# A change to a kernel

A Trainium2 kernel in raw Bass. Each change is traced through the code before it is run; then its result is given, and at the end why.

## The inputs

From the reference program:

~~~python
kernel_name = 'mk_adj_ffn_d1_adj_r2_5c47db'
~~~

The reference program's inputs, by name, type and shape:

~~~text
x: float32 [2048, 256]
adj: int32 [2048, 2048]
nodemask: int32 [2048]
L0_gnn_h_target: float32 [2048, 256]
L0_gnn_ln1_scale: float32 [256]
L0_gnn_ln1_bias: float32 [256]
L0_gnn_Wq: float32 [256, 256]
L0_gnn_bq: float32 [256]
L0_gnn_Wk: float32 [256, 256]
L0_gnn_bk: float32 [256]
L0_gnn_Wv: float32 [256, 256]
L0_gnn_bv: float32 [256]
L0_gnn_Wo: float32 [256, 256]
L0_gnn_bo: float32 [256]
L0_gnn_ln2_scale: float32 [256]
L0_gnn_ln2_bias: float32 [256]
L0_gnn_W1: float32 [256, 1024]
L0_gnn_W2: float32 [1024, 256]
L0_ffn_gate_w: float32 [8, 256]
L0_ffn_w1: float32 [8, 1024, 256]
L0_ffn_b1: float32 [8, 1024]
L0_ffn_w2: float32 [8, 256, 1024]
L0_ffn_b2: float32 [8, 256]
~~~

## The kernel

This version passes the check below. Parts that the changes do not touch are left out, as marked.

~~~python
from contextlib import ExitStack
import concourse.bass as bass
from concourse import mybir
ALU = mybir.AluOpType
ACT = mybir.ActivationFunctionType
AX = mybir.AxisListType
F32 = mybir.dt.float32
F32R = mybir.dt.float32r
BF16 = mybir.dt.bfloat16
F16 = mybir.dt.float16
I32 = mybir.dt.int32
U32 = mybir.dt.uint32
P = 128
EPS = 1e-5
NO_EDGE = -(2.0**100)
WSCALE = 64.0
def at_least(eng, sem, value):
    if not isinstance(value, int) or value > 0:
        eng.wait_ge(sem, value)
def graph_attention_and_experts(nc, x, adj, adjT, nodemask, h_target, ln1_scale, ln1_bias, Wq, bq, Wk, bk, Wv, bv,
                                Wo, bo, ln2_scale, ln2_bias, W1, W2, gate_wT, w1T, b1, w2T, b2, out, stop=9):
    T, D = x.shape
    NT = T // P
    DC = D // P
    H = 8
    HD = D // H
# ... lines 27 to 29 left out
    GT = 4
    NG = NT // GT
    QSCALE = float(HD) ** -0.5
    KR = 3 * HD
    F = W1.shape[1]
    FC = F // P
    E, _, HE = w1T.shape
    HC = HE // P
    ctx = ExitStack()
    with ctx:
        def sem(name):
            return ctx.enter_context(nc.semaphore(name))
# ... lines 42 to 51 left out
        ps = ctx.enter_context(nc.psum_tensor("ps", [P, 8, 512], F32))
        ident = sb("ident", [P, P], F32)
        identb = sb("identb", [P, P], BF16)
        m01 = sb("m01", [P, NT], F32)
        minus_half = sb("minus_half", [P, NT], F32)
# ... lines 57 to 64 left out
        ctx.enter_context(ph12)
        v_all = sb("v_all", [P, NT, H, 2, HD], F32, ph12)
        x_in = sem("x_in")
        h_in = sem("h_in")
        small_in = sem("small_in")
        w_in = sem("w_in")
        stat_step = sem("stat_step")
# ... lines 72 to 77 stand in the diff
        hs_ready = sem("hs_ready")
        ht_ready = sem("ht_ready")
        tr_ready = sem("tr_ready")
        tr_copied = sem("tr_copied")
        kq_ready = sem("kq_ready")
        kq_high = sem("kq_high")
        kq_split = sem("kq_split")
        v_ready = sem("v_ready")
        v_ones = sem("v_ones")
        v_stored = sem("v_stored")
        kq_out = [sem("kq_out0"), sem("kq_out1")]
        ht_out = sem("ht_out")
        wq_scaled = sem("wq_scaled")
        pool_step = sem("pool_step")
        with ph1:
            def s1(name, shape, dt):
                return sb(name, shape, dt, ph1)
            xs = s1("xs", [P, NT, D], F32)
            hh = s1("hh", [P, NT, D], F32)
            sT = s1("sT", [P, 2, DC, GT * P], F32)
            kq_hi = s1("kq_hi", [P, 2, 512], F32R)
            kq_lo = s1("kq_lo", [P, 2, 512], F32R)
            wqkv = s1("wqkv", [P, 3, DC, D], F32)
            ln_s = s1("ln_s", [P, D], F32)
            ln_b = s1("ln_b", [P, D], F32)
            bv_b = s1("bv_b", [P, D], F32)
            bkq = s1("bkq", [P, 2, DC], F32)
            nm_i = s1("nm_i", [P, NT], I32)
            stats = s1("stats", [P, 3, NT, 6], F32)
            mean = s1("mean", [P, 3, NT], F32)
            var = s1("var", [P, 3, NT], F32)
            rstd = s1("rstd", [P, 3, NT], F32)
            tmp = s1("tmp", [P, 4, NT], F32)
            block = nc.Block()
            with block:
                @block.sync
                def _(sp):
                    sp.dma_start(xs[:, :, :], x.rearrange("(i p) d -> p i d", p=P)).then_inc(x_in, 16)
                    sp.dma_start(hh[:, :, :], h_target.rearrange("(i p) d -> p i d", p=P)).then_inc(h_in, 16)
                    sp.dma_start(ln_s[:, :], ln1_scale.partition_broadcast(P)).then_inc(small_in, 16)
                    sp.dma_start(ln_b[:, :], ln1_bias.partition_broadcast(P)).then_inc(small_in, 16)
                    sp.dma_start(nm_i[:, :], nodemask.rearrange("(i p) -> p i", p=P),
                                 allow_slow_non_contiguous=True).then_inc(small_in, 16)
                    sp.dma_start(bv_b[:, :], bv.partition_broadcast(P)).then_inc(small_in, 16)
                    for n, w in enumerate((Wk, Wq, Wv)):
                        sp.dma_start(wqkv[:, n, :, :], w.rearrange("(c p) n -> p c n", p=P)).then_inc(w_in, 16)
                    for n, w in enumerate((bk, bq)):
                        sp.dma_start(bkq[:, n, :], w.rearrange("(c p) -> p c", p=P),
                                     allow_slow_non_contiguous=True).then_inc(w_in, 16)
                    for n, stack in enumerate((k_stack, q_stack)):
                        with sp.Fori(0, NG) as g:
                            for c in range(DC):
                                sp.wait_ge(kq_split, n * NG * DC + DC * g + c + 1)
                                for r, part in enumerate((kq_hi, kq_lo, kq_hi) if n == 0 else (kq_hi, kq_hi, kq_lo)):
                                    sp.dma_start(stack[4 * c:4 * c + 4, r, :, bass.ds(g * 512, 512)],
                                                 part[:, c, :].bitcast(F32))\
                                        .then_inc(kq_out[c], 16)
                    sp.wait_ge(ht_ready, NT)
                    sp.dma_start(ht_rows.rearrange("(i p) d -> p i d", p=P), hh[:, :, :]).then_inc(ht_out, 16)
                    sp.wait_ge(ht_out, 16)
                    for c in range(DC):
                        sp.wait_ge(kq_out[c], 2 * NG * 3 * 16)
                @block.gpsimd
                def _(pool):
                    pool.memset(minus_half[:, :], -0.5).then_inc(const_ready, 1)
                    pool.memset(v_all[:, :, :, 1, :], 1.0).then_inc(v_ones, 1)
                    pool.memset(ident[:, :], 0.0).then_inc(pool_step, 1)
                    pool.memset(identb[:, :], 0.0).then_inc(pool_step, 1)
                    pool.wait_ge(pool_step, 2)
                    for m in (ident, identb):
# ... lines 148 to 161 stand in the diff
                    def then(ins):
                        steps[0] += 1
                        ins.then_inc(stat_step, 1)
                        dve.wait_ge(stat_step, steps[0])
                    def moments(n):
                        e, o = stats[:, n, :, 1], stats[:, n, :, 4]
                        dve.tensor_tensor(tmp[:, 0, :], e, o, ALU.add)
                        dve.tensor_tensor(tmp[:, 1, :], e, o, ALU.subtract)
                        then(dve.tensor_tensor(tmp[:, 2, :], stats[:, n, :, 2], stats[:, n, :, 5], ALU.add))
                        dve.tensor_scalar(mean[:, n, :], tmp[:, 0, :], 0.5, None, ALU.mult)
                        then(dve.tensor_tensor(tmp[:, 3, :], tmp[:, 1, :], tmp[:, 1, :], ALU.mult))
# ... lines 173 to 216 stand in the diff
                            dve.wait_ge(kq_high, k + 1)
                            dve.scalar_tensor_tensor(out=kq_lo[:, c, :], in0=ps[:, 2 + c, :], scalar=bkq[:, n, c:c + 1],
                                                     in1=kq_hi[:, c, :].bitcast(F32), op0=ALU.add, op1=ALU.subtract)\
                                .then_inc(kq_split, 1)
                    with dve.Fori(0, NG) as g:
                        split_low(0, g)
                        for i in range(GT):
                            dve.wait_ge(v_ready, GT * g + i + 1)
                            dve.tensor_tensor(v_all[:, GT * g + i, :, 0, :],
# ... lines 226 to 295 stand in the diff
        UPT = T // 512
        maxima_scores = sem("maxima_scores")
        maxima_read = sem("maxima_read")
        negmax_ready = sem("negmax_ready")
        negmax_turned = sem("negmax_turned")
        shift_high = sem("shift_high")
        shift_split = sem("shift_split")
# ... lines 303 to 315 left out
        ones_ready = sem("ones_ready")
        ph2 = ExitStack()
        with ph2:
            def s2(name, shape, dt):
                return sb(name, shape, dt, ph2)
            ks = s2("ks", [KR + 2, H, T], F32R)
            qs = s2("qs", [KR + 2, 4, TB], F32R)
            maskA = s2("maskA", [P, TPB, T], BF16)
            maskB = s2("maskB", [P, 2, NT, TB], BF16)
# ... lines 325 to 340 left out
            block = nc.Block()
            with block:
                @block.sync
                def _(sp):
                    def load_q(n, b, h):
                        sp.dma_start(qs[0:KR, h % 4, :].bitcast(F32), q_rows[h, :, bass.ds(b * TB, TB)])\
# ... lines 347 to 349 left out
                    def load_adjB(b, h):
                        sp.dma_start(adjB[:, h % 2, :, :], adjT_t[:, 2 * h:2 * h + 2, bass.ds(b * TB, TB)])\
                            .then_inc(adjB_in[h % 2], 16)
                    def store_shift(n, h):
                        sp.wait_ge(shift_split, n + 1)
                        for r, rows in enumerate((shift_hi, shift_lo)):
                            sp.dma_start(qs[KR + r:KR + r + 1, h % 4, :].bitcast(F32), rows[:, h % 2, :].bitcast(F32))\
                                .then_inc(shift_rows[h % 4], 16)
                    def store_context(n, b, h):
                        wait_apart(sp, context_summed, n + 2)
                        at = bass.ds(b * TB, TB)
# ... lines 361 to 363 left out
                    sp.dma_start(ks[0:KR, 0, :].bitcast(F32), k_rows[0, :, :]).then_inc(k_in[0], 16)
                    for a in range(2):
                        load_adjA(a, a)
                    for h in range(1, 3):
                        load_q(h, 0, h)
                        sp.dma_start(ks[0:KR, h, :].bitcast(F32), k_rows[h, :, :]).then_inc(k_in[h], 16)
# ... lines 370 to 378 left out
                    for h in range(3, H):
                        sp.dma_start(ks[0:KR, h, :].bitcast(F32), k_rows[h, :, :]).then_inc(k_in[h], 16)
                    with sp.Fori(0, NB) as b:
# ... lines 382 to 395 left out
                            if h == H - 1:
                                store_context(n, b, h)
                    for i in range(2):
                        sp.wait_ge(context_out[i], 16 + 32 * NB * H // 2)
                    for i in range(4):
                        sp.wait_ge(q_in[i], 16 * (NB * H // 4 + (1 if i < 3 else 0)))
                        sp.wait_ge(shift_rows[i], 32 * (NB * H // 4 + (1 if i == 0 else 0)))
# ... lines 403 to 411 stand in the diff
                        dve.memset(credit[:, 3 + i:4 + i], 0.0).then_inc(context_out[i], 16)
                    def mask_a(b, a):
                        dve.wait_ge(adjA_in[a % 2], 16 * (b * (TPB // 2) + a // 2 + 1))
                        dve.tensor_scalar(maskA[:, a, :], adjA[:, a % 2, :], 0.0, NO_EDGE, ALU.is_equal, ALU.mult)\
                            .then_inc(maskA_ready, 1)
                    def mask_b(b, h):
                        dve.wait_ge(adjB_in[h % 2], 16 * (b * (H // 2) + h // 2 + 1))
                        dve.tensor_scalar(maskB[:, b % 2, 2 * h:2 * h + 2, :], adjB[:, h % 2, :, :], 0.0, NO_EDGE,
                                          ALU.is_equal, ALU.mult).then_inc(maskB_ready, 1)
                    def turned_shift(n, par):
# ... lines 422 to 425 left out
                        dve.tensor_tensor(shift_lo[:, par, :], turned, shift_hi[:, par, :].bitcast(F32),
                                          ALU.subtract).then_inc(shift_split, 1)
                    def add_halves(n, b, h):
                        dve.wait_ge(context_out[h % 2], 16 + 32 * (b * (H // 2) + h // 2))
                        dve.wait_ge(part_ready, n + 1)
                        dve.tensor_tensor(total[:, h % 2, :], ps[0:2 * HD, 6 + h % 2, :], part[:, :], ALU.add)\
                            .then_inc(context_summed, 1)
                    def maxima(n, par, beside):
                        for u in range(UNITS):
                            a, k = u // UPT, u % UPT
                            wait_apart(dve, maxima_scores, UNITS * n + u + 1)
                            dve.tensor_tensor_reduce(masked[:, k, :], ps[:, u % 2, :],
                                                     maskA[:, a, k * 512:(k + 1) * 512],
                                                     1.0, NO_EDGE, ALU.add, ALU.max,
# ... lines 440 to 469 left out
                    with dve.Fori(0, NB) as b:
                        for h in range(H):
                            step(b * H + h, b, h)
                @block.scalar
                def _(act):
                    def copy_half(n, h):
                        act.wait_ge(context_added, 8 * n + 10)
                        act.wait_ge(context_summed, n + 1)
                        act.activation(part[:, :], ps[2 * HD:4 * HD, 6 + h % 2, :], ACT.Copy).then_inc(part_ready, 1)
                    act.wait_ge(ones_ready, 1)
                    act.activation(credit[0:2, 5:6], ks[KR:KR + 2, 0, 0:1].bitcast(F32), ACT.Copy)\
                        .then_inc(weights_ready, 1)
                    with act.Fori(0, NB) as b:
                        for h in range(H):
                            n = b * H + h
                            for j in range(8):
                                act.wait_ge(scores_ready, 8 * n + j + 1)
                                act.wait_ge(context_added, 8 * n + j + 1)
                                act.activation(weights[:, j % 2, :, :], ps[:, 2 + 2 * (j % 2):4 + 2 * (j % 2), :],
                                               ACT.Exp).then_inc(weights_ready, 1)
                                if j == 0 and h:
                                    copy_half(n - 1, h - 1)
                            if h == H - 1:
                                copy_half(n, h)
                @block.tensor
                def _(pe):
                    def piece(n, b, h, u):
# ... lines 497 to 500 left out
                        at_least(pe, maxima_read, UNITS * n + u - 1)
                        pe.matmul(ps[:, u % 2, :], qs[0:KR, h % 4, a * P:(a + 1) * P],
                                  ks[0:KR, h, k * 512:(k + 1) * 512], start=True, stop=True)\
# ... lines 504 to 509 left out
                    def key_scores(n, b, h, j):
# ... lines 511 to 514 left out
                        at_least(pe, weights_ready, 8 * n + j)
                        for i in range(2):
                            bank = ps[:, 2 + 2 * (j % 2) + i, :]
                            pe.matmul(bank, ks[:, h, (2 * j + i) * P:(2 * j + i + 1) * P], qs[:, h % 4, :],
                                      start=True, stop=False)
                            mm = pe.matmul(bank, identb[:, :], maskB[:, b % 2, 2 * j + i, :], start=False, stop=True)
                        mm.then_inc(scores_ready, 1)
                    def add_context(n, h, j):
                        pe.wait_ge(weights_ready, 8 * n + j + 2)
                        for i in range(2):
                            mm = pe.matmul(ps[2 * i * HD:2 * (i + 1) * HD, 6 + h % 2, :],
                                           v_all[:, 2 * j + i, h, :, :].rearrange("p t d -> p (t d)"),
# ... lines 527 to 540 stand in the diff
                            n = b * H + h
                            b1_, h1 = (b, h + 1) if h + 1 < H else (b + 1, 0)
                            b2_, h2 = (b, h + 2) if h + 2 < H else (b + 1, h + 2 - H)
                            for j in range(8):
                                piece(n + 2, b2_, h2, 2 * j)
                                if j < 7:
                                    key_scores(n, b, h, j + 1)
                                else:
# ... lines 549 to 559 left out
        ROW = 272
# ... lines 561 to 588 left out
        def stage_high(act, s, n):
            act.wait_ge(wst_in[n], 16 * s + 16)
            act.activation(wall[:, s, n, 0, :], wst[:, n, :], ACT.Copy, scale=WSCALE).then_inc(wst_high[n], 1)
        def stage_low(dve, s, n):
            dve.wait_ge(wst_high[n], s + 1)
            dve.scalar_tensor_tensor(out=wall[:, s, n, 1, :], in0=wst[:, n, :], scalar=WSCALE,
                                     in1=wall[:, s, n, 0, :], op0=ALU.mult, op1=ALU.subtract)\
# ... lines 596 to 599 left out
        with ph3:
# ... lines 601 to 627 left out
            rows = s3("rows", [P, TPB, ROW], F32)
# ... lines 629 to 648 left out
            tokens = s3("tokens", [P, NT], F32)
# ... lines 650 to 702 left out
            block = nc.Block()
            with block:
                @block.sync
                def _(sp):
                    def load_inv(b):
                        for h in range(H):
                            at = h % (H // DC) * HD
                            sp.dma_start(rT[at:at + HD, h // (H // DC), :],
                                         inv_sums[h, bass.ds(b * TB, TB)].partition_broadcast(HD)).then_inc(inv_in, 16)
# ... lines 712 to 716 left out
                    def load_h(b, p):
                        sp.dma_start(htb[:, p, :, :], ht_rows[bass.ds(b * TB, TB), :]
                                     .rearrange("(a p) d -> p a d", p=P)).then_inc(h3_in[p], 16)
                    def load_x(b, p):
                        sp.dma_start(xb[:, p, :, :], x[bass.ds(b * TB, TB), :]
# ... lines 722 to 730 left out
                    for n, w in enumerate((W1, W2)):
# ... lines 732 to 738 left out
                    def load_context(b, at):
                        wait_apart(sp, attn_ready, TPB * b)
                        sp.dma_start(cT[:, :, :], ctx_cols[:, bass.ds(at * TB, TB)]
                                     .rearrange("(c p) t -> p c t", p=P)).then_inc(ctx_in, 16)
                        load_inv(at)
                    def store_x1(b, bb, p):
                        sp.wait_ge(x1_ready, TPB * (b + 1) + 1)
                        load_h((b + 2) % NB, p)
                        sp.dma_start(sum_rows[bass.ds(b * TB, TB), :].rearrange("(a p) d -> p a d", p=P),
# ... lines 748 to 752 left out
                    with sp.Fori(0, NB // 2) as bb:
# ... lines 754 to 763 left out
                    for e in range(E):
                        r = sp.value_load(counts[0:1, 0, e:e + 1], min_val=0, max_val=T)
                        sp.dma_start(expert_rows[bass.ds(r + e * REGION, P), :], pad[:, :]).then_inc(pads_out, 16)
# ... lines 767 to 773 left out
                @block.gpsimd
                def _(pool):
                    pool.memset(pad[:, :], 0.0).then_inc(c3_step, 1)
                    pool.wait_ge(c3_step, 1)
                    pool.iota(pad[:, D + E:D + E + 1], pattern=[[0, 1]], base=T, channel_multiplier=1,
                              allow_small_or_imprecise_dtypes=True).then_inc(c3_ready, 1)
                    pool.iota(tokens[:, :], pattern=[[P, NT]], base=0, channel_multiplier=1,
# ... lines 781 to 788 left out
                    pool.memset(rows[:, :, D + E:ROW], 0.0).then_inc(c3_ready, 1)
# ... lines 790 to 794 left out
                    def inverse_root(k, b):
                        pool.wait_ge(var3[k], b + 1)
                        pool.tensor_tensor(mo3[:, k, 7, :], mo3[:, k, 6, :], minus_half[:, 0:TPB], ALU.pow)\
                            .then_inc(rstd3[k], 1)
# ... lines 799 to 807 left out
                    def scale_context(b):
                        pool.wait_ge(ctx_in, 16 * b + 16)
                        pool.wait_ge(inv_in, 16 * H * (b + 1))
                        pool.tensor_tensor(cT[:, :, :], cT[:, :, :], rT[:, :, :], ALU.mult).then_inc(ctx_scaled, 1)
# ... lines 812 to 824 left out
                    pool.wait_ge(scattered, 16 * (TOPK * NT + 1))
                @block.vector
                def _(dve):
# ... lines 828 to 843 left out
                    def moments(k, mark, settle):
# ... lines 845 to 855 left out
                        dve.scalar_tensor_tensor(out=m[:, 6, :], in0=m[:, 2, :], scalar=1.0 / D, in1=m[:, 5, :],
                                                 op0=ALU.mult, op1=ALU.add).then_inc(var3[k], 1)
# ... lines 858 to 874 left out
                    def second_norm(b, p, at):
# ... lines 876 to 883 left out
                        for a in range(TPB):
                            dve.tensor_tensor(u3[:, a, :], u3[:, a, :], s2_b[:, :], ALU.mult).then_inc(h2_scaled, 1)
                        dve.wait_ge(h2_scaled, TPB * b + TPB)
                        for a in range(TPB):
                            dve.scalar_tensor_tensor(out=htb[:, p, a, :], in0=sh2_b[:, :],
                                                     scalar=m01[:, bass.ds(at + a, 1)], in1=u3[:, a, :],
                                                     op0=ALU.mult, op1=ALU.add).then_inc(h2_ready, 1)
# ... lines 891 to 918 left out
                    def expert_rows_of(b, p):
                        dve.wait_ge(rstd3[1], b + 1)
                        dve.wait_ge(scattered, 16 * TOPK * TPB * b + 16)
                        for a in range(TPB):
                            dve.tensor_scalar(rows[:, a, 0:D], xb[:, p, a, :], mo3[:, 1, 3, a:a + 1],
                                              mo3[:, 1, 7, a:a + 1], ALU.subtract, ALU.mult).then_inc(xn_ready, 1)
# ... lines 925 to 953 left out
                    def send(b):
# ... lines 955 to 968 left out
                        dve.tensor_copy(rows[:, :, D + E], tokens[:, bass.ds(b * TPB, TPB)]).then_inc(rows_ready, 1)
# ... lines 970 to 1038 left out
                    def then(ins):
                        steps[0] += 1
                        ins.then_inc(link_e, 1)
                        dve.wait_ge(link_e, steps[0])
# ... lines 1043 to 1067 left out
                def _(act):
                    def high_turned(b, p):
                        for c in range(DC):
                            act.wait_ge(h2T_ready, DC * b + c + 1)
                            act.activation(hT[:, p, 0, c, :], ps[:, 2 + c, :], ACT.Copy).then_inc(h2T_high, 1)
                    def hidden_high(b, f):
                        act.wait_ge(g_split, FC * b + f + 1)
                        act.wait_ge(up_ready, FC * b + f + 1)
                        act.activation(g32[:, f % 2, :], ps[:, f % 2, :], ACT.Gelu_apprx_tanh,
                                       scale=1.0 / WSCALE).then_inc(gelu_ready, 1)
                        act.wait_ge(gelu_ready, FC * b + f + 1)
                        act.wait_ge(down_done, FC * b + f + 1)
                        act.activation(gT[:, 0, f % 2, :], g32[:, f % 2, :], ACT.Copy).then_inc(g_high, 1)
                    def copy_xnT(b):
                        act.wait_ge(xnT_ready, b + 1)
                        act.activation(xnT[:, :, :], ps[:, 2:4, :], ACT.Copy).then_inc(xnT_copied, 1)
                    def gap_exponential(b):
                        act.wait_ge(gap_ready, b + 1)
                        act.activation(gap[:, 1, :], gap[:, 0, :], ACT.Exp).then_inc(gap_exp, 1)
                    for n in range(2):
                        stage_high(act, 0, n)
                    high_turned(0, 0)
                    with act.Fori(0, NB // 2) as bb:
                        for p in range(2):
                            b = 2 * bb + p
                            for f in range(FC):
                                hidden_high(b, f)
                                if f in (1, 3, 5):
                                    stage_high(act, *beside(p, f // 2, bb))
                                if p and f == 4:
                                    copy_xnT(b - 1)
                                if p and f == 7:
                                    gap_exponential(b - 1)
                            high_turned(b + 1, 1 - p)
                        copy_xnT(b)
                        gap_exponential(b)
                @block.tensor
                def _(pe):
                    def attention_out(b):
                        pe.wait_ge(ctx_scaled, b + 1)
                        for a in range(TPB):
                            for c in range(DC):
                                mm = pe.matmul(ps[:, 2 + a // 2, a % 2 * D:(a % 2 + 1) * D],
                                               cT[:, c, a * P:(a + 1) * P], wo[:, c, :],
                                               start=(c == 0), stop=(c == DC - 1))
                            mm.then_inc(attn_ready, 1)
                    def turn_h2(b, p):
                        pe.wait_ge(h2_ready, TPB * b + TPB)
                        for c in range(DC):
                            for a in range(TPB):
                                mm = pe.transpose(ps[:, 2 + c, a * P:(a + 1) * P], htb[:, p, a, c * P:(c + 1) * P],
                                                  ident[:, :])
                            mm.then_inc(h2T_ready, 1)
                    def hidden(b, p, f):
                        if f >= 2:
                            pe.wait_ge(gelu_ready, FC * b + f - 1)
                        for n, (w, h) in enumerate(((0, 0), (0, 1), (1, 0))):
                            for c in range(DC):
                                mm = pe.matmul(ps[:, f % 2, :], up(0, w, c, f), hT[:, p, h, c, :],
                                               start=(n == 0 and c == 0), stop=(n == 2 and c == DC - 1))
                        mm.then_inc(up_ready, 1)
                    def back(b, f):
# ... lines 1130 to 1132 left out
                        for a in range(TPB):
                            for n, (g, w) in enumerate(((0, 0), (0, 1), (1, 0))):
                                mm = pe.matmul(ps[:, 4 + a, 0:D], gT[:, g, f % 2, a * P:(a + 1) * P], down(0, w, f),
                                               start=(f == 0 and n == 0), stop=(f == FC - 1 and n == 2))
                        mm.then_inc(down_done, 1)
                    def turn_xn(b):
                        pe.wait_ge(xn_ready, TPB * b + TPB)
                        for c in range(DC):
                            for a in range(TPB):
                                mm = pe.transpose(ps[:, 2 + c, a * P:(a + 1) * P], rows[:, a, c * P:(c + 1) * P],
                                                  ident[:, :])
                        mm.then_inc(xnT_ready, 1)
                    def gates(b):
                        pe.wait_ge(xnT_copied, b + 1)
                        for a in range(TPB):
                            for c in range(DC):
                                mm = pe.matmul(ps[:, 2, a * E:(a + 1) * E], xnT[:, c, a * P:(a + 1) * P],
                                               gw[:, c, :], start=(c == 0), stop=(c == DC - 1))
                        mm.then_inc(gates_ready, 1)
                    def ranks(b):
# ... lines 1153 to 1157 left out
                        for k in range(TPB):
                            mm = pe.matmul(ps[:, 3, TPB * E:(TPB + 1) * E], onesb[:, :], member[:, k, :],
                                           start=(k == 0), stop=(k == TPB - 1))
                        mm.then_inc(rank_ready, 1)
# ... lines 1162 to 1205 left out
        with ph4:
# ... lines 1207 to 1235 left out
            block = nc.Block()
            with block:
                @block.sync
                def _(sp):
                    for q in range(2):
                        sp.dma_start(xr[:, q, :], expert_rows[bass.ds(first_row(sp, q), P), :]).then_inc(row_in[q], 16)
                    for s in LATE:
                        for n in range(2):
                            load_stage(sp, s, n)
                    with sp.Fori(0, NBLK // 2) as jj:
                        for q in range(2):
                            j = 2 * jj + q
                            sp.wait_ge(xT_ready, j + 1)
                            sp.wait_ge(meta_ready, j + 1)
                            sp.dma_start(xr[:, q, :], expert_rows[bass.ds(first_row(sp, j + 2), P), :])\
                                .then_inc(row_in[q], 16)
                    for q in range(2):
                        sp.wait_ge(added[q], 16 * (NBLK // 2 + 1))
                    sp.dma_start(out[:, :], sum_rows[0:T, :]).then_inc(out_done, 16)
                    sp.wait_ge(out_done, 16)
                    for q in range(2):
                        sp.wait_ge(row_in[q], 16 * (NBLK // 2 + 1))
                @block.gpsimd
                def _(pool):
                    for i in range(2):
                        pool.dma_start(sum_rows[T + i * (P // 2):T + (i + 1) * (P // 2), :],
                                       pad[i * (P // 2):(i + 1) * (P // 2), 0:D]).then_inc(added[i], 16)
                    with pool.Fori(0, NBLK // 2) as jj:
                        for q in range(2):
                            j = 2 * jj + q
                            pool.wait_ge(y_step, 2 * j + 2)
                            pool.wait_ge(y_ready, j + 3)
                            wait_apart(pool, added[1 - q], 16 * (jj + 1 + q))
                            pool.indirect_dma_start(
                                out=sum_rows[:, :], in_=y4[:, q, :], in_offset=None,
                                out_offset=bass.IndirectOffsetOnAxis(ap=ids[:, q, :], axis=0),
                                bounds_check=T + P - 1, compute_op=ALU.add).then_inc(added[q], 16)
                @block.vector
                def _(dve):
# ... lines 1275 to 1315 left out
                def _(act):
                    def high_rows(j, q):
                        act.wait_ge(xT_ready, j + 1)
                        act.activation(xT[:, q, 0, :], ps[:, 6 + q, 0:D], ACT.Copy).then_inc(xT_high, 1)
                    def middle(j, q):
                        e = expert(act, j)
                        for m in range(HC):
                            if m % 4 == 0:
                                act.wait_ge(mid_ready, 2 * j + m // 4 + 1)
                            act.activation(g4[:, q, m * P:(m + 1) * P],
                                           ps[:, 2 * q + m // 4, m % 4 * P:(m % 4 + 1) * P], ACT.Gelu,
                                           bias=b1s[:, e, m:m + 1], scale=1.0 / WSCALE).then_inc(mid_gelu, 1)
                        act.wait_ge(mid_gelu, HC * j + HC)
                        act.activation(gT4[:, 0, q, :], g4[:, q, :], ACT.Copy).then_inc(mid_high, 1)
                    for n in range(2):
                        stage_high(act, LATE[0], n)
                    act.wait_ge(c_in, 32)
                    for q in range(2):
                        high_rows(q, q)
                    middle(0, 0)
                    for n in range(2):
                        stage_high(act, LATE[1], n)
                    with act.Fori(0, NBLK // 2) as jj:
                        for q in range(2):
                            j = 2 * jj + q
                            high_rows(j + 2, q)
                            middle(j + 1, 1 - q)
                @block.tensor
                def _(pe):
                    def turn_rows(j, q, loads):
                        pe.wait_ge(row_in[q], loads)
                        for c in range(DC):
                            mm = pe.transpose(ps[:, 6 + q, c * P:(c + 1) * P], xr[:, q, c * P:(c + 1) * P],
                                              ident[:, :])
                        mm.then_inc(xT_ready, 1)
                    def first_half(j, q, e):
# ... lines 1352 to 1355 left out
                        for m in range(HC):
                            for c in range(DC):
                                for n, (w, x_) in enumerate(((0, 0), (0, 1), (1, 0))):
                                    mm = pe.matmul(ps[:, 2 * q + m // 4, m % 4 * P:(m % 4 + 1) * P],
                                                   up(s, w, c, m), xT[:, q, x_, c * P:(c + 1) * P],
                                                   start=(n == 0 and c == 0), stop=(n == 2 and c == DC - 1))
                            if m % 4 == 3:
                                mm.then_inc(mid_ready, 1)
                    def second_half(j, q, e):
# ... lines 1365 to 1367 left out
                        for m in range(HC):
                            for n, (g, w) in enumerate(((0, 0), (0, 1), (1, 0))):
                                mm = pe.matmul(ps[:, 4 + q, 0:D], gT4[:, g, q, m * P:(m + 1) * P], down(s, w, m),
                                               start=(m == 0 and n == 0), stop=(m == HC - 1 and n == 2))
                        mm.then_inc(end_ready, 1)
# ... lines 1373 to 1411 left out
~~~

## The check

Each version is built for the chip and then run in the instruction-level simulator with its race detector on. The run must end, and the outputs must be finite and agree with the reference within bounds. A version can fail by a data race, a semaphore race, a deadlock, NaN or inf, wrong values, a read of memory that it has not written, or a refusal by the build. The simulator fills memory that was never written with NaN and refuses most reads of bytes that still belong to an earlier tile. The race detector takes semaphore waits and drains, with what follows from them, as order. Queue order serves between TensorE's matmuls and transposes, except in the row-tile case below; on another engine it does not order a compute instruction's write after an earlier compute instruction's read, whatever the distance. It also counts as data races, when nothing orders them, two engines on one PSUM bank and 32-partition quadrant, reads included; two matmuls from different row tiles of one tiling mode into one bank and quadrant; and two Pool instructions in which different Q7 cores both read or both write the same 16 partitions, the cores being counted from each operand's start partition. A wait on an engine's compute instruction covers its earlier compute instructions. Most reads of SBUF or PSUM bytes last written under another tensor's name are refused, padding included.

## Change 1, to the kernel above

~~~diff
--- before.py
+++ after.py
@@ -72,6 +72,7 @@
         var_ready = sem("var_ready")
         rstd_ready = sem("rstd_ready")
         dve_step = sem("dve_step")
+        xn_ready1 = sem("xn_ready1")
         xn_scaled = sem("xn_scaled")
         hn_ready = sem("hn_ready")
         hn_scaled = sem("hn_scaled")
@@ -148,14 +149,20 @@
                         pool.affine_select(out=m[:, :], in_=m[:, :], compare_op=ALU.not_equal, fill=1.0, base=0,
                                            pattern=[[-1, P]], channel_multiplier=1).then_inc(const_ready, 1)
                     pool.wait_ge(const_ready, 1)
-                    for n in range(3):
-                        pool.wait_ge(var_ready, n + 1)
+                    def inverse_root(n, turn):
+                        pool.wait_ge(var_ready, turn)
                         pool.tensor_tensor(rstd[:, n, :], var[:, n, :], minus_half[:, :], ALU.pow)\
                             .then_inc(rstd_ready, 1)
+                    def scale_rows(rows, normalised, scaled):
+                        with pool.Fori(0, NT) as i:
+                            pool.wait_ge(normalised, i + 1)
+                            pool.tensor_tensor(rows[:, i, :], rows[:, i, :], ln_s[:, :], ALU.mult).then_inc(scaled, 1)
+                    inverse_root(0, 1)
+                    inverse_root(2, 2)
                     pool.wait_ge(small_in, 64)
-                    with pool.Fori(0, NT) as i:
-                        pool.wait_ge(hn_ready, i + 1)
-                        pool.tensor_tensor(hh[:, i, :], hh[:, i, :], ln_s[:, :], ALU.mult).then_inc(hn_scaled, 1)
+                    scale_rows(xs, xn_ready1, xn_scaled)
+                    inverse_root(1, 3)
+                    scale_rows(hh, hn_ready, hn_scaled)
                 @block.vector
                 def _(dve):
                     steps = [0]
@@ -173,44 +180,46 @@
                         then(dve.tensor_scalar(tmp[:, 3, :], tmp[:, 3, :], 0.25, EPS, ALU.mult, ALU.add))
                         dve.scalar_tensor_tensor(out=var[:, n, :], in0=tmp[:, 2, :], scalar=1.0 / D, in1=tmp[:, 3, :],
                                                  op0=ALU.mult, op1=ALU.add).then_inc(var_ready, 1)
-                    for n, (src, arrived) in enumerate(((xs, x_in), (hh, h_in))):
-                        dve.wait_ge(arrived, 16)
+                    def tile_stats(n, src, done):
                         with dve.Fori(0, NT) as i:
                             dve.bn_stats(stats[:, n, i, :], src[:, i, :]).then_inc(dve_step, 1)
-                        dve.wait_ge(dve_step, NT * (n + 1))
+                        dve.wait_ge(dve_step, done)
                         moments(n)
-                        if n == 0:
-                            dve.wait_ge(small_in, 64)
-                            then(dve.tensor_scalar(m01[:, :], nm_i[:, :], 1.0, None, ALU.is_equal))
-                            dve.wait_ge(w_in, 16 * 5)
-                            dve.tensor_scalar(wqkv[:, 1, :, :], wqkv[:, 1, :, :], QSCALE, None, ALU.mult)\
-                                .then_inc(wq_scaled, 1)
-                            dve.tensor_scalar(bkq[:, 1, :], bkq[:, 1, :], QSCALE, None, ALU.mult)\
-                                .then_inc(wq_scaled, 1)
+                    def normalise(n, rows, done):
+                        with dve.Fori(0, NT) as i:
+                            dve.tensor_scalar(rows[:, i, :], rows[:, i, :], mean[:, n, bass.ds(i, 1)],
+                                              rstd[:, n, bass.ds(i, 1)], ALU.subtract, ALU.mult).then_inc(done, 1)
+                    def shift(rows, scaled, done):
+                        with dve.Fori(0, NT) as i:
+                            dve.wait_ge(scaled, i + 1)
+                            dve.scalar_tensor_tensor(out=rows[:, i, :], in0=ln_b[:, :], scalar=m01[:, bass.ds(i, 1)],
+                                                     in1=rows[:, i, :], op0=ALU.mult, op1=ALU.add).then_inc(done, 1)
+                    dve.wait_ge(x_in, 16)
+                    tile_stats(0, xs, NT)
+                    dve.wait_ge(small_in, 64)
+                    then(dve.tensor_scalar(m01[:, :], nm_i[:, :], 1.0, None, ALU.is_equal))
                     dve.wait_ge(rstd_ready, 1)
                     with dve.Fori(0, NT) as i:
                         dve.tensor_scalar(xs[:, i, :], xs[:, i, :], mean[:, 0, bass.ds(i, 1)], rstd[:, 0, bass.ds(i, 1)],
                                           ALU.subtract, ALU.mult).then_inc(dve_step, 1)
-                        dve.wait_ge(dve_step, 2 * NT + 2 * i + 1)
+                        dve.wait_ge(dve_step, NT + 2 * i + 1)
                         dve.bn_stats(stats[:, 2, i, :], xs[:, i, :]).then_inc(dve_step, 1)
-                    dve.wait_ge(dve_step, 4 * NT)
+                    dve.wait_ge(dve_step, 3 * NT)
                     moments(2)
+                    dve.wait_ge(w_in, 16 * 5)
+                    dve.tensor_scalar(wqkv[:, 1, :, :], wqkv[:, 1, :, :], QSCALE, None, ALU.mult)\
+                        .then_inc(wq_scaled, 1)
+                    dve.tensor_scalar(bkq[:, 1, :], bkq[:, 1, :], QSCALE, None, ALU.mult)\
+                        .then_inc(wq_scaled, 1)
                     dve.wait_ge(rstd_ready, 2)
+                    then(dve.tensor_tensor(rstd[:, 2, :], rstd[:, 2, :], m01[:, :], ALU.mult))
+                    normalise(2, xs, xn_ready1)
+                    dve.wait_ge(h_in, 16)
+                    tile_stats(1, hh, 4 * NT)
+                    shift(xs, xn_scaled, hs_ready)
+                    dve.wait_ge(rstd_ready, 3)
                     then(dve.tensor_tensor(rstd[:, 1, :], rstd[:, 1, :], m01[:, :], ALU.mult))
-                    with dve.Fori(0, NT) as i:
-                        dve.tensor_scalar(hh[:, i, :], hh[:, i, :], mean[:, 1, bass.ds(i, 1)], rstd[:, 1, bass.ds(i, 1)],
-                                          ALU.subtract, ALU.mult).then_inc(hn_ready, 1)
-                    dve.wait_ge(rstd_ready, 3)
-                    then(dve.tensor_tensor(rstd[:, 2, :], rstd[:, 2, :], m01[:, :], ALU.mult))
-                    base = 4 * NT
-                    with dve.Fori(0, NT) as i:
-                        dve.tensor_scalar(xs[:, i, :], xs[:, i, :], mean[:, 2, bass.ds(i, 1)], rstd[:, 2, bass.ds(i, 1)],
-                                          ALU.subtract, ALU.mult).then_inc(dve_step, 1)
-                        dve.wait_ge(dve_step, base + 2 * i + 1)
-                        dve.tensor_tensor(xs[:, i, :], xs[:, i, :], ln_s[:, :], ALU.mult).then_inc(dve_step, 1)
-                        dve.wait_ge(dve_step, base + 2 * i + 2)
-                        dve.scalar_tensor_tensor(out=xs[:, i, :], in0=ln_b[:, :], scalar=m01[:, bass.ds(i, 1)],
-                                                 in1=xs[:, i, :], op0=ALU.mult, op1=ALU.add).then_inc(hs_ready, 1)
+                    normalise(1, hh, hn_ready)
                     def split_low(n, g):
                         for c in range(DC):
                             k = n * NG * DC + DC * g + c
@@ -226,70 +235,67 @@
                                               ps[:, 4 + i, 0:D].rearrange("p (h d) -> p h d", d=HD),
                                               bv_b[:, :].rearrange("p (h d) -> p h d", d=HD), ALU.add)\
                                 .then_inc(v_stored, 1)
-                    with dve.Fori(0, NT) as i:
-                        dve.wait_ge(hn_scaled, i + 1)
-                        dve.scalar_tensor_tensor(out=hh[:, i, :], in0=ln_b[:, :], scalar=m01[:, bass.ds(i, 1)],
-                                                 in1=hh[:, i, :], op0=ALU.mult, op1=ALU.add).then_inc(ht_ready, 1)
+                    shift(hh, hn_scaled, ht_ready)
                     with dve.Fori(0, NG) as g:
                         split_low(1, g)
                 @block.scalar
                 def _(act):
                     act.wait_ge(w_in, 16 * 5)
-                    for n in range(2):
-                        if n:
+                    def copy_turned(k):
+                        act.wait_ge(tr_ready, k + 1)
+                        act.activation(sT[:, k % 2, :, :], ps[:, 0:2, :], ACT.Copy).then_inc(tr_copied, 1)
+                    copy_turned(0)
+                    for k in range(2 * NG):
+                        n = k // NG
+                        if k == NG:
                             act.wait_ge(wq_scaled, 2)
-                        for g in range(NG):
-                            k = n * NG + g
-                            act.wait_ge(tr_ready, k + 1)
-                            act.activation(sT[:, n, :, :], ps[:, 0:2, :], ACT.Copy).then_inc(tr_copied, 1)
-                            for c in range(DC):
-                                act.wait_ge(kq_ready, DC * k + c + 1)
-                                at_least(act, kq_out[c], 48 * k)
-                                act.activation(kq_hi[:, c, :], ps[:, 2 + c, :], ACT.Identity, bias=bkq[:, n, c:c + 1])\
-                                    .then_inc(kq_high, 1)
+                        if k + 1 < 2 * NG:
+                            copy_turned(k + 1)
+                        for c in range(DC):
+                            act.wait_ge(kq_ready, DC * k + c + 1)
+                            at_least(act, kq_out[c], 48 * k)
+                            act.activation(kq_hi[:, c, :], ps[:, 2 + c, :], ACT.Identity, bias=bkq[:, n, c:c + 1])\
+                                .then_inc(kq_high, 1)
                 @block.tensor
                 def _(pe):
                     pe.wait_ge(const_ready, 3)
                     pe.wait_ge(w_in, 16 * 5)
-                    def turn(src, ready, n, g, first):
-                        k = n * NG + g
+                    def turn(k):
+                        n, g = k // NG, k % NG
+                        src, ready = ((xs, hs_ready), (hh, ht_ready))[n]
+                        at_least(pe, tr_copied, k)
                         for i in range(GT):
                             pe.wait_ge(ready, GT * g + i + 1)
-                            if i == 0 and not first:
-                                pe.wait_ge(tr_copied, k)
                             for c in range(DC):
                                 mm = pe.transpose(ps[:, c, i * P:(i + 1) * P],
                                                   src[:, GT * g + i, c * P:(c + 1) * P], ident[:, :])
                         mm.then_inc(tr_ready, 1)
+                    def project(k):
+                        for c in range(DC):
+                            at_least(pe, kq_split, DC * (k - 1) + c + 1 if k else 0)
+                            for j in range(DC):
+                                mm = pe.matmul(ps[:, 2 + c, :], wqkv[:, k // NG, j, c * P:(c + 1) * P],
+                                               sT[:, k % 2, j, :], start=(j == 0), stop=(j == DC - 1))
+                            mm.then_inc(kq_ready, 1)
+                    def values(g):
+                        for i in range(GT):
+                            at_least(pe, v_stored, GT * (g - 1) + i + 1 if g else 0)
+                            for j in range(DC):
+                                mm = pe.matmul(ps[:, 4 + i, 0:D], sT[:, g % 2, j, i * P:(i + 1) * P],
+                                               wqkv[:, 2, j, :], start=(j == 0), stop=(j == DC - 1))
+                            mm.then_inc(v_ready, 1)
+                    turn(0)
+                    for k in range(2 * NG):
+                        if k == NG:
+                            pe.wait_ge(wq_scaled, 2)
                         pe.wait_ge(tr_copied, k + 1)
-                    def project(n, g, first):
-                        k = n * NG + g
-                        for c in range(DC):
-                            if not first:
-                                pe.wait_ge(kq_split, DC * (k - 1) + c + 1)
-                            for j in range(DC):
-                                mm = pe.matmul(ps[:, 2 + c, :], wqkv[:, n, j, c * P:(c + 1) * P], sT[:, n, j, :],
-                                               start=(j == 0), stop=(j == DC - 1))
-                            mm.then_inc(kq_ready, 1)
-                    def values(g, first):
-                        for i in range(GT):
-                            if not first:
-                                pe.wait_ge(v_stored, GT * (g - 1) + i + 1)
-                            for j in range(DC):
-                                mm = pe.matmul(ps[:, 4 + i, 0:D], sT[:, 0, j, i * P:(i + 1) * P], wqkv[:, 2, j, :],
-                                               start=(j == 0), stop=(j == DC - 1))
-                            mm.then_inc(v_ready, 1)
-                    turn(xs, hs_ready, 0, 0, True)
-                    project(0, 0, True)
-                    values(0, True)
-                    for g in range(1, NG):
-                        turn(xs, hs_ready, 0, g, False)
-                        project(0, g, False)
-                        values(g, False)
-                    pe.wait_ge(wq_scaled, 2)
-                    for g in range(NG):
-                        turn(hh, ht_ready, 1, g, False)
-                        project(1, g, False)
+                        if k + 1 < NG:
+                            turn(k + 1)
+                        project(k)
+                        if k < NG:
+                            values(k)
+                        if NG <= k + 1 < 2 * NG:
+                            turn(k + 1)
         if stop == 1:
             return
         UNITS = TPB * T // 512
@@ -403,9 +409,11 @@
                     for i in range(2):
                         sp.wait_ge(adjA_in[i], 16 * (NB + 1) * TPB // 2)
                         sp.wait_ge(adjB_in[i], 16 * (NB + 1) * H // 2)
+                @block.gpsimd
+                def _(pool):
+                    pool.memset(ks[KR:KR + 2, :, :].bitcast(F32), 1.0).then_inc(ones_ready, 1)
                 @block.vector
                 def _(dve):
-                    dve.memset(ks[KR:KR + 2, :, :].bitcast(F32), 1.0).then_inc(ones_ready, 1)
                     dve.memset(credit[:, 0:1], 0.0).then_inc(context_summed, 1)
                     for i in range(2):
                         dve.memset(credit[:, 1 + i:2 + i], 0.0).then_inc(context_added, 1)
@@ -527,14 +535,14 @@
                                            weights[:, j % 2, i, :],
                                            start=(j == 0), stop=(j == 7), tile_position=(0, 2 * i * HD))
                         mm.then_inc(context_added, 1)
-                    pe.wait_ge(ones_ready, 1)
-                    pe.wait_ge(v_ones, 1)
                     for u in range(UNITS):
                         piece(0, 0, 0, u)
                     pe.wait_ge(negmax_ready, TPB)
                     pe.transpose(ps[0:TPB, 6, 0:P], negmax[:, 0, :], ident[:, :]).then_inc(negmax_turned, 1)
                     for u in range(UNITS):
                         piece(1, 0, 1, u)
+                    pe.wait_ge(ones_ready, 1)
+                    pe.wait_ge(v_ones, 1)
                     key_scores(0, 0, 0, 0)
                     with pe.Fori(0, NB) as b:
                         for h in range(H):
~~~

### Trace

1. The diff, hunk by hunk.
   - Semaphores: adds `xn_ready1`.
   - Pool, phase 1: the order of inverse roots becomes 0, 2, 1 (`rstd_ready` values 1, 2, 3). Pool now scales `xs` as well as `hh` by `ln_s`, over `xn_scaled` and `hn_scaled`.
   - Vector, phase 1: reorders statistics, normalisation and shift of `xs` and `hh`. `dve_step` counts become NT, 3·NT and 4·NT. The weight scaling moves after `moments(2)`.
   - Vector, later: the `ht_ready` loop becomes `shift(hh, hn_scaled, ht_ready)`, after the loop over `split_low(0, g)`.
   - Scalar: one loop over k = 0..2·NG-1, with `copy_turned(k + 1)` placed before the two `kq_hi` activations of k. `sT` is now indexed by `k % 2`.
   - Tensor: one loop over k, `turn(k + 1)` issued ahead for the first half and after `project(k)` from k = NG-1 on. Banks 0-1 (turn), 2-3 (project), 4-7 (values).
   - Phase 2: the memset of `ks[KR:KR + 2]` moves from Vector to Pool; the waits on `ones_ready` and `v_ones` move after the first pieces.

2. Do the `dve_step` counts fit? `tile_stats(0, xs, NT)` ends at NT. In the next loop, trip i starts at NT+2i, the normalisation adds one, and `dve.wait_ge(dve_step, NT + 2 * i + 1)` needs exactly that. Trip 0 needs NT+1; the last needs 3·NT-1; its `bn_stats` gives 3·NT. `tile_stats(1, hh, 4 * NT)` adds NT more. The counts agree, and no missing completion can be replaced by a later one.

3. Do Pool and Vector wait on each other in the new order? Vector raises `var_ready` to 1 in `moments(0)` and to 2 in `moments(2)`; Pool answers with `inverse_root(0, 1)` and `inverse_root(2, 2)`. Vector normalises `xs` with `xn_ready1`, Pool scales, Vector computes `moments(1)` and raises `var_ready` to 3 without needing Pool. `shift(xs, xn_scaled, hs_ready)` then waits for rows Pool can finish, since `scale_rows(xs, ...)` needs only `xn_ready1` and `small_in`. After it Pool reaches `inverse_root(1, 3)`, and Vector's `rstd_ready` 3 is met. `normalise(1, hh, hn_ready)` feeds the second Pool loop. This part runs to its end.

4. Is `tmp` reused safely by three calls of `moments`? The last instruction of each reads `tmp` rows 2 and 3 and increments `var_ready`. Before `moments(2)` Vector waits for `rstd_ready` 1, which follows `var_ready` 1; before `moments(1)` it waits for `rstd_ready` 2. So each earlier read is ordered before the next write. In-place `xs` and `hh` updates are likewise chained: `rstd_ready` 2 follows the `bn_stats` reads of `xs`, and `dve_step` 4·NT covers those of `hh`.

5. Is `sT[:, k % 2]` overwritten while still read? `copy_turned(k + 1)` writes the half that `project(k - 1)` and `values(k - 1)` read. It waits `tr_ready` k+2, which `turn(k + 1)` raises after those matmuls on the same engine. The Trainium skill's PSUM page states that matmuls start and complete in program order, so that wait covers them. Banks 0-1 are guarded by `at_least(pe, tr_copied, k)`.

6. Do the first trips progress? Tensor runs `turn(0)`, which needs `hs_ready` 1..4; Scalar copies it; Tensor sees `tr_copied` 1, runs `turn(1)`, `project(0)`, `values(0)`. Scalar runs `copy_turned(1)` (`tr_ready` 2), then the two `kq_hi` activations of k = 0. Vector's `split_low(0, 0)` takes `kq_high` 1..DC, then stores the values. All of `hs_ready` was produced before Vector entered this loop, so the look-ahead is fed while k+1 < NG.

7. What happens at k = NG-1, where the look-ahead crosses from `xs` to `hh`?
   - Scalar: k+1 = NG < 2·NG, so `copy_turned(NG)` comes first and executes `act.wait_ge(tr_ready, NG + 1)`. Its `kq_hi` activations for k = NG-1 stand behind that wait. Scalar has so far raised `kq_high` only to DC·(NG-1).
   - Tensor: `project(NG - 1)` needs `kq_split` up to DC·(NG-2)+c+1, and `values(NG - 1)` needs `v_stored` up to GT·(NG-1); both come from trip NG-2 and are met. Then `turn(NG)` has n = 1, g = 0, source `(hh, ht_ready)`, and waits `ht_ready` 1.
   - Vector: the only increments of `ht_ready` are in `shift(hh, hn_scaled, ht_ready)`, which follows the whole loop of `split_low(0, g)`. In its trip g = NG-1, c = 0, `dve.wait_ge(kq_high, k + 1)` needs DC·(NG-1)+1.

8. Can anything break that ring? `kq_high` is raised only by Scalar's activation behind `copy_turned(NG)`. `tr_ready` reaches NG+1 only through `turn(NG)`, as each turn raises it once. `ht_ready` stays 0 until Vector leaves the loop. Scalar waits for Tensor, Tensor for Vector, Vector for Scalar. Placing `turn(NG)` after `project(NG - 1)` frees the projection but not Scalar's copy order. The removed code did not have this: its Scalar loop finished the activations of each k before waiting for the next `tr_ready`.

9. Does it depend on NG or on timing? With NG = 1 the same case arises at k = 0. With any larger NG it is met at k = NG-1. No schedule avoids it, since all three waits stand in program order on their engines.

10. Remaining places. In phase 2 Pool's memset covers rows KR and KR+1 of `ks`, disjoint from the loads into `ks[0:KR]`. `piece` reads only `0:KR`; Scalar waits `ones_ready` before its read, and Tensor waits before `key_scores(0, 0, 0, 0)`, which takes all rows. `wq_scaled` 2 precedes the use of `wqkv[:, 1]` and `bkq[:, 1]`. Nothing there fails.

11. Weighing: no race or bad read was found ahead of the ring, and the ring of steps 7 and 8 is certain. The forecast is that phase 1 stops with Scalar at `tr_ready` NG+1, Tensor at `ht_ready` 1 and Vector at `kq_high` DC·(NG-1)+1: a deadlock.

Verdict before the run: it deadlocks (chance of passing: 2 in 100).

### Result

The version deadlocked.

~~~text
DeadlockException: Deadlock detected!
simulate(): machine quiescent with 23 timeline(s) still parked — deadlock:
  core 0 I-414: parked on SemWait { wait: SyncWait { sync_type: semaphore, id: 118, ant_name: Some("kq_high"), wait_mode: sem_ge_reg, wait_value: None, wait_reg: Some("DVE_tmp_411") }, receive_overhead_ns: 7 }
  core 0 I-529: parked on SemWait { wait: SyncWait { sync_type: semaphore, id: 115, ant_name: Some("tr_ready"), wait_mode: sem_ge_imm, wait_value: Some(5), wait_reg: None }, receive_overhead_ns: 8 }
  core 0 I-694: parked on SemWait { wait: SyncWait { sync_type: semaphore, id: 114, ant_name: Some("ht_ready"), wait_mode: sem_ge_imm, wait_value: Some(1), wait_reg: None }, receive_overhead_ns: 29 }
[cut]
~~~

## Trying a fix

Steps 7 and 8 found it: the message, cut after three waits, shows Scalar parked on `tr_ready` 5 (NG = 4), Tensor on `ht_ready` 1, and Vector on `kq_high`. A repair must issue Scalar's k = NG-1 activations before `copy_turned(NG)`; reordering there keeps the first half's look-ahead.

~~~diff
--- before.py
+++ after.py
@@ -250,5 +250,5 @@
                         if k == NG:
                             act.wait_ge(wq_scaled, 2)
-                        if k + 1 < 2 * NG:
+                        if k + 1 < NG:
                             copy_turned(k + 1)
                         for c in range(DC):
@@ -257,4 +257,6 @@
                             act.activation(kq_hi[:, c, :], ps[:, 2 + c, :], ACT.Identity, bias=bkq[:, n, c:c + 1])\
                                 .then_inc(kq_high, 1)
+                        if NG <= k + 1 < 2 * NG:
+                            copy_turned(k + 1)
                 @block.tensor
                 def _(pe):
~~~

Scalar now follows Tensor's order: copy ahead below NG, copy after the activations from the crossing on. Vector gets `kq_high` for k = NG-1, leaves its loop and raises `ht_ready`. Each `copy_turned` still runs once, and `tr_ready` still covers the last reads of the overwritten `sT` half. The remaining risk is a fault that the deadlock hid, chiefly around the Pool memset of `ks` in phase 2; the printed waits order it. Chance of passing: 88 in 100.

The patched version passed the check.

The patched version passed, so the ring is gone and no second fault showed behind it in the simulator; it was not run on a chip. The patch cures the fault by moving Scalar's copy and adds no wait. This order is not the only repair, as the try has it: with `shift(hh, hn_scaled, ht_ready)` placed before Vector's loop over `split_low(0, g)`, Tensor's wait for `ht_ready` would no longer lie behind `kq_high`, and the ring would be open too; that was not run. It gives up Scalar's early copy from k = NG-1 on, where Tensor already turns after `project(k)`; the look-ahead of the first half stays. The phase 2 hunks ran only together with the rest.

## Why change 1 failed

The rule comes from the code: each engine meets its waits in program order, so three engines hang when the increment that each one needs lies behind another's wait. In the kernel before change 1, Scalar waited for each `tr_ready` only after the preceding activations, and that order protected the crossing from `xs` to `hh`. A chip would hang as well, since the semaphores follow the same program.

The trace in hindsight. Step 7 decided the case, and step 8 closed the ring; both hold. The result confirms the two printed thresholds of step 11, and Vector is parked on `kq_high` as forecast, its value not printed. That phase 1 gets this far bears out the order of steps 2, 3 and 6. The phase 2 accesses that step 10 names lie beyond the parked waits, so the failing run did not test them. The patched version ran through them and passed, which agrees with that step, though its reading of `piece` and `key_scores` leaves unprinted lines aside.

To carry over. When a look-ahead stage is moved in front of the current trip's work on an engine, check on every trip, and above all on the one where its source changes, whether what it waits for is produced only after that same trip's work has been consumed.
